# A change to a kernel

A Trainium2 kernel in raw Bass. Each change is traced through the code before it is run; then its result is given, and at the end why.

## The inputs

From the reference program:

~~~python
kernel_name = 'mk_xattn_seq_d4_seqx_r8_b01fb3'
~~~

The reference program's inputs, by name, type and shape:

~~~text
x: float32 [8, 256, 256]
ctx_2048: float32 [8, 64, 256]
mask_BxS2_bf1: bool [8, 64]
mask_Bx1xSxS2_ff0: float32 [8, 1, 256, 64]
L0_xattn_Wq: float32 [256, 256]
L0_xattn_Wk: float32 [256, 256]
L0_xattn_Wv: float32 [256, 256]
L0_xattn_Wo: float32 [256, 256]
L0_xattn_ln_gamma: float32 [256]
L0_xattn_ln_beta: float32 [256]
L0_xattn_gate: float32 [1]
L1_xattn_Wq: float32 [256, 256]
L1_xattn_bq: float32 [256]
L1_xattn_Wk: float32 [256, 64]
L1_xattn_bk: float32 [64]
L1_xattn_Wv: float32 [256, 64]
L1_xattn_bv: float32 [64]
L1_xattn_Wo: float32 [256, 256]
L1_xattn_bo: float32 [256]
L1_xattn_gamma: float32 [256]
L1_xattn_beta: float32 [256]
L2_xattn_ln1_w: float32 [256]
L2_xattn_ln1_b: float32 [256]
L2_xattn_q_w: float32 [256, 256]
L2_xattn_q_b: float32 [256]
L2_xattn_k_w: float32 [256, 256]
L2_xattn_k_b: float32 [256]
L2_xattn_v_w: float32 [256, 256]
L2_xattn_v_b: float32 [256]
L2_xattn_cproj_w: float32 [256, 256]
L2_xattn_cproj_b: float32 [256]
L2_xattn_ln2_w: float32 [256]
L2_xattn_ln2_b: float32 [256]
L2_xattn_fc_w: float32 [256, 1024]
L2_xattn_fc_b: float32 [1024]
L2_xattn_proj_w: float32 [1024, 256]
L2_xattn_proj_b: float32 [256]
L3_xattn_ln1_scale: float32 [256]
L3_xattn_ln1_offset: float32 [256]
L3_xattn_wq1: float32 [256, 2048]
L3_xattn_bq1: float32 [2048]
L3_xattn_wk1: float32 [256, 2048]
L3_xattn_bk1: float32 [2048]
L3_xattn_wv1: float32 [256, 2048]
L3_xattn_bv1: float32 [2048]
L3_xattn_wo1: float32 [2048, 256]
L3_xattn_bo1: float32 [256]
L3_xattn_bias_k1: float32 [1, 1, 16, 128]
L3_xattn_bias_v1: float32 [1, 1, 16, 128]
L3_xattn_ln2_scale: float32 [256]
L3_xattn_ln2_offset: float32 [256]
L3_xattn_wq2: float32 [256, 2048]
L3_xattn_bq2: float32 [2048]
L3_xattn_wk2: float32 [256, 2048]
L3_xattn_bk2: float32 [2048]
L3_xattn_wv2: float32 [256, 2048]
L3_xattn_bv2: float32 [2048]
L3_xattn_wo2: float32 [2048, 256]
L3_xattn_bo2: float32 [256]
L3_xattn_bias_k2: float32 [1, 1, 16, 128]
L3_xattn_bias_v2: float32 [1, 1, 16, 128]
L3_xattn_ln_mlp_scale: float32 [256]
L3_xattn_ln_mlp_offset: float32 [256]
L3_xattn_w_fc1: float32 [256, 1024]
L3_xattn_b_fc1: float32 [1024]
L3_xattn_w_fc2: float32 [1024, 256]
L3_xattn_b_fc2: float32 [256]
~~~

## The kernel

This version passes the check below. Parts that the changes do not touch are left out, as marked.

~~~python
from contextlib import ExitStack
import concourse.bass as bass
from concourse import mybir
F32 = mybir.dt.float32
F32R = mybir.dt.float32r
BF16 = mybir.dt.bfloat16
U8 = mybir.dt.uint8
ALU = mybir.AluOpType
ACT = mybir.ActivationFunctionType
X = mybir.AxisListType.X
P = 128
D = 256
DC = D // P
B, T, S = 8, 256, 64
TT = T // P
CTX = B * S
CN = CTX // P
H3, K3 = 16, 128
F = 4 * D
FC = F // P
GS = 1024
GH = GS // S
BANK = 512
# ... lines 24 to 33 left out
N_COLS = _n
ROWS = ["l1_bo", "l1_g", "l1_b", "l2_bo", "l2_pb", "l3_bo1", "l3_bo2", "l3_pb"]
ROWS_EARLY = 4
LOWEST = -3.3895313892515355e38
LAYERS = [
# ... lines 39 to 42 left out
UNITS = [(layer, b) for layer in range(3) for b in range(B)]
NU = len(UNITS)
FIRST = [0]
for _l, _b in UNITS:
    FIRST.append(FIRST[-1] + LAYERS[_l]["tiles"])
NK = FIRST[-1]
UNIT_OF = [u for u in range(NU) for _ in range(FIRST[u], FIRST[u + 1])]
def tiles_of(u):
    return [(k, (k - FIRST[u]) // 2, (k - FIRST[u]) % 2) for k in range(FIRST[u], FIRST[u + 1])]
# ... lines 52 to 55 left out
        self.engine, self.known = engine, {}
    def wait_ge(self, sem, value):
        if self.known.get(sem.name, 0) < value:
            self.known[sem.name] = value
            self.engine.wait_ge(sem, value)
def carve(region):
    at = 0
    def cut(*shape):
        nonlocal at
        n = 1
        for s in shape:
            n *= s
        assert at + n <= region.shape[1], "region full"
        v, at = region[:, at:at + n], at + n
        if len(shape) == 1:
            return v
        names = "abcd"[:len(shape)]
        return v.rearrange(f"p ({' '.join(names)}) -> p {' '.join(names)}", **dict(zip(names, shape)))
    return cut
def build(nc, A, out):
    with ExitStack() as ctx:
        def sb(name, shape, dt=F32):
            return ctx.enter_context(nc.sbuf_tensor(name, shape, dt))
        def sem(name):
            return ctx.enter_context(nc.semaphore(name))
        sc = [ctx.enter_context(nc.psum_tensor(f"scores{i}", [P, GS], F32)) for i in range(2)]
        work = [ctx.enter_context(nc.psum_tensor(f"work{i}", [P, BANK], F32)) for i in range(4)]
# ... lines 83 to 91 left out
        ctxT = sb("ctxT", [P, DC, CTX])
        cols = sb("cols", [P, N_COLS])
        rows_late = sb("rows_late", [P, len(ROWS) - ROWS_EARLY, D])
        ident = sb("ident", [P, P])
        minus_half = sb("minus_half", [P, CN])
        ones_bf = sb("ones_bf", [P, P], BF16)
# ... lines 98 to 110 left out
        mask_u8 = sb("mask_u8", [P, CTX], U8)
        cut = carve(w3)
        w_small = {f"l{i}_w{k}": cut(DC, D) for i in range(3) for k in "qkvo"}
        kT_small = [cut(DC, CTX) for _ in range(2)]
        kdiag = [cut(GS) for _ in range(4)]
        probsT = [cut(8, TT, P) for _ in range(2)]
        probsT.append(probsT_sb[:, :, :].rearrange("p (q t) n -> p q t n", t=TT))
        cut = carve(pair[0])
        ctx_region = cut(2 * CN * D)
        aT = cut(DC, CTX)
        mask_tok = cut(B * TT, S)
        rows_early = cut(ROWS_EARLY, D)
# ... lines 123 to 129 stand in the diff
        cut = carve(ctx_region)
        probs4 = cut(GS + H3)
        halves = cut(GH, S // 2)
# ... lines 133 to 138 stand in the diff
        recT_bufs = [cut(DC * T), cut(DC * T)]
        spread = [cut(TT, D) for _ in range(2)]
        quarters = [cut(GH, S // 4) for _ in range(2)]
        probs = [*probs_bufs, probs3, probs4]
        fixed = [act_bufs[:, i, :].rearrange("p (c t) -> p c t", c=DC) for i in range(4)]
        srcT = [fixed[0], fixed[1], more[0]]
        norm = [fixed[2], fixed[3], more[1]]
        at = pair_at[1] + 4 * (2 * DC * F + 2 * DC * T + 2 * FC * T)
# ... lines 147 to 159 left out
        cut = carve(pair[0][:, 2 * (n_kq + n_vo):])
        ln_rows = cut(2, 2, D)
        wq_products = cut(4, D)
        cut = carve(pair[1][:, 2 * (n_kq + n_vo) + 1536:])
# ... lines 164 to 177 left out
        at = pair_at[1] + 4 * (2 * DC * F + 2 * DC * T)
        m2_src = [parts_at("m2_src0", late_at, DC, T), parts_at("m2_src1", at + n_hid, DC, T)]
        cut = carve(hid_and_probs)
# ... lines 181 to 186 left out
        cut = carve(w3[:, 2 * WN:3 * WN])
        hid_whole = [cut(2, T) for _ in range(4)]
        def col(name, i=0, n=1):
            return cols[:, COL_AT[name] + i:COL_AT[name] + i + n]
        def row(name):
            i = ROWS.index(name)
            return rows_early[:, i, :] if i < ROWS_EARLY else rows_late[:, i - ROWS_EARLY, :]
        def xb(b):
# ... lines 195 to 201 stand in the diff
        names += [f"l3_w{k}_{g}" for k in "qkvo" for g in range(4)]
        s_in = {n: sem(f"in_{n}") for n in names}
        s_out = sem("s_out")
        pe_ctx, pe_key, pe_v, pe_x, pe_q = (sem(f"pe_{n}") for n in ("ctx", "key", "v", "x", "q"))
        pe_sc, pe_pT, pe_av, pe_rT, pe_wo, pe_bo = (sem(f"pe_{n}") for n in ("sc", "pT", "av", "rT", "wo", "bo"))
# ... lines 207 to 213 stand in the diff
        d_mask, d_diff, d_aT = (sem(f"d_{n}") for n in ("mask", "diff", "aT"))
        d_bn, d_agg, d_masked, d_norm = (sem(f"d_{n}") for n in ("bn", "agg", "masked", "norm"))
        d_max, d_seen, d_ts, d_rec, d_o, d_res, d_bo = (sem(f"d_{n}") for n in
                                                               ("max", "seen", "ts", "rec", "o", "res", "bo"))
        d_mT, d_mr, d_lT, d_bias, d_vT = (sem(f"d_{n}") for n in ("mT", "mr", "lT", "bias", "vT"))
        d_lmax, d_clamp, d_lsub, d_eb = (sem(f"d_{n}") for n in ("lmax", "clamp", "lsub", "eb"))
        d_rows, d_wt, d_wq, d_vs = (sem(f"d_{n}") for n in ("rows", "wt", "wq", "vs"))
        d_sum, d_den, d_lrec, d_lr = (sem(f"d_{n}") for n in ("sum", "den", "lrec", "lr"))
        d_wl, d_sl, d_hl, d_part = (sem(f"d_{n}") for n in ("wl", "sl", "hl", "part"))
        p_const, p_rstd, p_kd, p_half, p_sum, p_spr = (sem(f"p_{n}") for n in ("const", "rstd", "kd", "half", "sum", "spr"))
        p_xb, p_mul, p_l1, p_xm, p_xl, p_pr = (sem(f"p_{n}") for n in ("xb", "mul", "l1", "xm", "xl", "pr"))
        p_wg, p_zero, p_sub, p_var, p_shift, p_wl = (sem(f"p_{n}") for n in ("wg", "zero", "sub", "var", "shift", "wl"))
# ... lines 226 to 276 left out
        def late_tiles(u):
            return range(FIRST[u - 1] + LAYERS[UNITS[u - 1][0]]["tiles"] // 2, FIRST[u]) if 0 < u <= NU else range(0)
        def sync(e):
# ... lines 280 to 299 stand in the diff
            load("mask_tok", mask_tok, A["mask_tok"].rearrange("(n p) s -> p n s", p=P))
# ... lines 301 to 306 stand in the diff
                heads, ks = slice(4 * g, 4 * g + 4), slice(4 * g * K3, (4 * g + 4) * K3)
                for k, dst, part in (("k", w3_wk, ks), ("q", w3_wq, heads), ("v", w3_wv, ks), ("o", w3_wo, heads)):
                    if k not in which:
                        continue
                    src = A[f"l3_w{k}{a}"]
# ... lines 312 to 317 left out
            e.wait_ge(d_res, NU)
# ... lines 319 to 336 left out
            for b in range(B):
                e.wait_ge(d_mr, B + b + 1)
                nc.sync.dma_start(y[:, TT * b:TT * (b + 1), :], xb(b)).then_inc(s_out, 16)
            e.wait_ge(s_out, 16 * B)
        def tensor(e):
            e = Waits(e)
            mm, tr = nc.tensor.matmul, nc.tensor.transpose
# ... lines 344 to 348 left out
            def context(src, c, bank):
                for n in range(CN):
                    last = tr(bank[:, n * P:(n + 1) * P], src[:, n, c * P:(c + 1) * P], ident[:, :])
                last.then_inc(pe_ctx, 1)
            def keys(layer, o, bank):
                L = LAYERS[layer]
                e.wait_ge(s_in[f"l{layer}_wk"], 16)
# ... lines 356 to 362 stand in the diff
                last.then_inc(pe_key, 1)
            def output_bias(layer):
                e.wait_ge(s_in[f"l{layer}_wo"], 16)
                e.wait_ge(s_in["cols"], 16)
                e.wait_ge(a_key, 2 * layer + 1)
# ... lines 368 to 370 left out
                last.then_inc(pe_bo, 1)
            def values(u):
                layer, b = UNITS[u]
# ... lines 374 to 383 stand in the diff
                    for j in range(2):
                        last = mm(work[3][j * S:(j + 1) * S, 0:D], src[:, c, b * S:(b + 1) * S], w[:, c, :],
                                  start=(c == 0), stop=(c == DC - 1), skip_group_check=True)
# ... lines 387 to 401 stand in the diff
                    e.wait_ge(*NORMS["l2", b])
                    src = norm[b % 3]
                transposes(work[2], src).then_inc(pe_x, 1)
            def queries(u):
# ... lines 406 to 453 stand in the diff
                    e.wait_ge(a_pT, 2 * (k - 1) + half + 1)
                    for q in range(4):
                        last = tr(work[half][:, q * P:(q + 1) * P], probs[k % 4][:, (4 * half + q) * P:(4 * half + q + 1) * P],
                                  ident[:, :])
                    last.then_inc(pe_pT, 1)
            def reciprocals_transposed(u):
                e.wait_ge(*spread_done(u))
                e.wait_ge(a_vd, min(u + 3, NU))
                e.wait_ge(a_qT, min(u + 2, NU))
                if u + 1 < NU and 1 in (UNITS[u][0], UNITS[u + 1][0]):
                    e.wait_ge(a_qT, u + 3)
                if u == NU - 1:
                    e.wait_ge(d_mT, 2)
                for c in range(DC):
                    for t in range(TT):
                        last = tr(work[3][:, c * T + t * P:c * T + (t + 1) * P], spread[u % 2][:, t, c * P:(c + 1) * P],
                                  ident[:, :])
                last.then_inc(pe_rT, 1)
            def weighted(u):
# ... lines 473 to 479 stand in the diff
                    for i in range(2):
                        for r in range(4):
# ... lines 482 to 486 left out
            def output(u):
                layer, _ = UNITS[u]
                w = w_small[f"l{layer}_wo"]
                e.wait_ge(s_in[f"l{layer}_wo"], 16)
                e.wait_ge(d_o, u + 1)
                if layer == 1:
                    e.wait_ge(d_part, 9)
                    e.wait_ge(p_const, 6)
# ... lines 495 to 501 left out
            def next_layer(u):
                if u + 3 < NU and UNITS[u + 3][1] == 0:
                    layer = UNITS[u + 3][0]
                    e.wait_ge(d_res, u - 1)
                    keys(layer, 0, work[2])
                    e.wait_ge(a_qT, u + 1)
# ... lines 508 to 528 left out
            def hidden(b, f):
# ... lines 530 to 535 left out
                else:
                    e.wait_ge(d_seen, NK - 1 + f // 2)
# ... lines 538 to 543 left out
            def projected(b):
# ... lines 545 to 552 left out
                for t in range(TT):
                    for f in range(FC):
                        last = products(work[b % 2][:, t * D:(t + 1) * D],
# ... lines 556 to 575 stand in the diff
                    scores(*tiles_of(u)[0])
                    probs_transposed(late[0])
                    if len(late) == 2:
# ... lines 579 to 590 left out
                    scores(*tiles_of(u)[3])
                    probs_transposed(tiles[1])
# ... lines 593 to 618 stand in the diff
                        reciprocals_transposed(u - 1)
                        weighted(u - 1)
# ... lines 621 to 814 left out
            for j in STEPS:
                key, value, i = key_of(j), value_of(j), input_of(j)
# ... lines 817 to 849 left out
        def vector(e):
# ... lines 851 to 853 left out
            def ln_stats(what, src, tiles):
# ... lines 855 to 859 left out
                for t in range(tiles):
                    v.bn_stats(st[:, 12 * t:12 * t + 6], src[:, t, :]).then_inc(d_bn, 1)
# ... lines 862 to 872 left out
            def affine(bank, dst, gamma, beta, done):
                for c in range(DC):
                    v.tensor_scalar(dst[:, c, :], bank[:, c * T:(c + 1) * T], col(gamma, c), col(beta, c), ALU.mult,
                                    ALU.add).then_inc(done, 1)
            e.wait_ge(s_in["ctx"], 16)
            ln_stats("ctx", ctx_raw, CN)
# ... lines 879 to 886 stand in the diff
            for i, row_of in enumerate((slice(0, 1), slice(S, S + 1))):
                v.tensor_scalar(mask_row["l2"][row_of, :], mask_u8[row_of, :], -1.0, -LOWEST, ALU.add,
                                ALU.mult).then_inc(d_mask, 1)
            e.wait_ge(d_mask, 2)
            for row_of in (slice(0, 1), slice(S, S + 1)):
                v.tensor_scalar(mask_row["l0"][row_of, :], mask_row["l2"][row_of, :], -LOWEST, None,
                                ALU.mult).then_inc(d_mask, 1)
            def tile_max(k, g, t):
                u = UNIT_OF[k]
                layer, b = UNITS[u]
                if layer == 1 and t == 1 and k >= FIRST[B] + 2:
                    e.wait_ge(p_sub, (k - FIRST[B]) // 2)
# ... lines 899 to 901 left out
                e.wait_ge(pe_sc, k + 1)
                if layer == 1:
                    msk = mask_tok[:, TT * b + t, :].unsqueeze(1).broadcast_to([P, GH, S])
                    e.wait_ge(s_in["mask_tok"], 16)
# ... lines 906 to 912 left out
                    if t == 0:
                        last.then_inc(d_masked, 1)
                        e.wait_ge(d_masked, (k - FIRST[B]) // 2 + 1)
                    else:
                        last.then_inc(d_seen, 1)
                        e.wait_ge(d_seen, k + 1)
                    s3 = masked
                v.tensor_reduce(smax[k % 2][:, 0:GH], s3, X, ALU.max).then_inc(d_max, 1)
            def probs_free(k):
                if k >= 4:
# ... lines 923 to 929 stand in the diff
                bmax = smax[k % 2][:, 0:GH].unsqueeze(2).broadcast_to([P, GH, S])
                e.wait_ge(d_max, k + 1)
                probs_free(k)
                s3 = sc[k % 2][:, :].rearrange("p (h s) -> p h s", s=S)
                v.tensor_tensor(e3, s3, bmax, ALU.subtract).then_inc(d_seen, 1)
            def tile_sums(k):
# ... lines 936 to 938 left out
                v.tensor_reduce(sums[u % 2][:, k - FIRST[u], :], quarters[k % 2], X, ALU.add).then_inc(d_ts, 1)
            def unit_reciprocals(u):
                n = LAYERS[UNITS[u][0]]["tiles"]
                e.wait_ge(d_ts, FIRST[u + 1])
# ... lines 943 to 945 left out
            def unit_normal(u):
                e.wait_ge(pe_av, group_of(FIRST[u + 1]))
                e.wait_ge(a_rT, u + 1)
                e.wait_ge(pe_wo, u - 1)
                v.tensor_tensor(flat(oT_bufs[u % 2]), work[2][:, :], recT_bufs[u % 2], ALU.mult).then_inc(d_o, 1)
            def unit_residual(u):
                layer, b = UNITS[u]
                y3 = work[2][:, :].rearrange("p (t d) -> p t d", t=TT)
# ... lines 954 to 959 stand in the diff
                    if layer == 2:
                        e.wait_ge(p_xb, b + 1)
                    v.tensor_tensor(xb(b), y3, xb(b), ALU.add).then_inc(d_res, 1)
            def output_bias(layer):
                e.wait_ge(pe_bo, layer)
                e.wait_ge(s_in["rows_early"], 16)
                v.tensor_tensor(row(f"l{layer}_bo"), work[2][:, 0:D], row(f"l{layer}_bo"), ALU.add).then_inc(d_bo, 1)
            def bias_parted():
# ... lines 968 to 970 left out
                e.wait_ge(p_const, 6)
# ... lines 972 to 983 left out
            def mlp_stats(b):
                e.wait_ge(d_res, 2 * B + b + 1)
# ... lines 986 to 992 stand in the diff
            def mlp_weight_low(q):
                w, q = divmod(q, 4)
                n = mlp_raw.shape[2] // 4
                high, low = (flat(v)[:, q * n:(q + 1) * n] for v in (m2_w1, m2_w2)[w])
                e.wait_ge(a_wh, 4 * w + q + 1)
                v.tensor_tensor(low, mlp_raw[:, w, q * n:(q + 1) * n], high.bitcast(F32), ALU.subtract).then_inc(d_wl, 1)
            def mlp_affine(b):
                i = NU + b
                e.wait_ge(pe_mx, b + 1)
                if b < 3:
                    e.wait_ge(pe_q, i - 2)
# ... lines 1004 to 1006 left out
            def mlp_source_low(b):
                e.wait_ge(a_sh, b + 1)
                e.wait_ge(d_mT, 2 * b + 2)
                v.tensor_tensor(m2_src[b % 2][1], srcT[(NU + b) % 3], m2_src[b % 2][0].bitcast(F32), ALU.subtract).then_inc(d_sl, 1)
# ... lines 1011 to 1018 left out
            for a in "12":
                v.tensor_scalar(col(f"l3_bq{a}", 0, H3), col(f"l3_bq{a}", 0, H3), 1.0 / D, None,
                                ALU.mult).then_inc(d_diff, 1)
            for u in range(NU + 2):
# ... lines 1023 to 1025 left out
                late = late_tiles(u)
# ... lines 1027 to 1062 left out
                if ended[0] == 1:
                    e.wait_ge(d_res, u - 1)
# ... lines 1065 to 1079 left out
                if coming[0] == 2:
                    b = coming[1]
                    e.wait_ge(p_l1, b + 1)
                    ln_stats(("l2", b), xb(b), TT)
                if NU - 3 <= u < NU - 1:
# ... lines 1085 to 1093 stand in the diff
                    mlp_weight_low(q)
                if u == 5:
                    bias_parted()
# ... lines 1097 to 1102 left out
            def wq_sums(a, g):
# ... lines 1104 to 1106 left out
                e.wait_ge(s_in[f"l3_wq_{g}"], 16 * a)
# ... lines 1108 to 1120 left out
            def value_sums(a, q):
                e.wait_ge(s_in[f"l3_wo_{q}"], 16 * a)
# ... lines 1123 to 1187 left out
            def tile_shifted(j):
                pr, st = probs_l3[j % 3], smax[j % 2]
                e3, m = pr[:, 0:GS].rearrange("p (h s) -> p h s", s=S), st[:, 0:H3]
                s3 = sc[j % 2][:, :].rearrange("p (h s) -> p h s", s=S)
                e.wait_ge(pe_ls, j + 1)
                v.tensor_reduce(m, s3, X, ALU.max).then_inc(d_lmax, 1)
                e.wait_ge(d_lmax, j + 1)
                v.tensor_scalar(m, m, 0.0, None, ALU.max).then_inc(d_clamp, 1)
                e.wait_ge(d_clamp, j + 1)
                if j >= 3:
                    e.wait_ge(pe_lpT, 2 * (j - 3) + 2)
                v.tensor_tensor(e3, s3, m.unsqueeze(2).broadcast_to([P, H3, S]), ALU.subtract).then_inc(d_lsub, 1)
                v.tensor_scalar(pr[:, GS:GS + H3], m, -1.0, None, ALU.mult).then_inc(d_eb, 1)
# ... lines 1201 to 1290 left out
            mlp_residual(2 * B - 1)
        def scalar(e):
            e = Waits(e)
# ... lines 1294 to 1301 stand in the diff
                    for c in range(DC):
                        last = act(dst[:, c, :], work[2][:, c * T:(c + 1) * T], ACT.Identity, bias=col("l2_b1", c),
                                   scale=col("l2_g1", c))
                last.then_inc(a_sT, 1)
            def unit_queries(u):
                bq = LAYERS[UNITS[u][0]]["bq"]
                dst = qT_bufs[u % 3]
                e.wait_ge(pe_q, u + 1)
                if u >= 3:
                    e.wait_ge(pe_sc, FIRST[u - 2])
                if bq is None:
                    last = act(dst, work[3][:, :].rearrange("p (c t) -> p c t", c=DC), ACT.Copy)
                else:
                    for c in range(DC):
                        last = act(dst[:, c, :], work[3][:, c * T:(c + 1) * T], ACT.Identity, bias=col(bq, c))
                last.then_inc(a_qT, 1)
            def unit_keys(layer, o, bank):
# ... lines 1319 to 1321 left out
                if layer == 2:
                    e.wait_ge(p_kd, B)
                if bk is None:
                    act(dst, bank[:, :], ACT.Copy).then_inc(a_key, 1)
                else:
                    act(dst, bank[:, :], ACT.Identity, bias=col(bk, o)).then_inc(a_key, 1)
            def unit_values(u):
                layer, b = UNITS[u]
                hd, vd = LAYERS[layer]["hd"], vdiag[u % 3]
# ... lines 1331 to 1336 left out
                for h in range(2):
                    if layer == 1:
                        src = work[3][:, 0:D].rearrange("p (q e h m) -> p q e h m", e=2, h=2, m=8)[:, :, :, h, :]
                        dst = flat(vd).rearrange("p (q r m) -> p q r m", r=8, m=8)[:, :, h:8:6, :]
                    else:
                        src = work[3][:, 0:D].rearrange("p (q h m) -> p q h m", h=2, m=hd)[:, :, h, :]
# ... lines 1343 to 1345 left out
            def key_diagonal(u):
                layer, b = UNITS[u]
                kd = kdiag[u % 4].rearrange("p (c i s) -> p c i s", c=DC, s=S)
# ... lines 1349 to 1377 left out
            def reciprocals_spread(u):
                n, dst = LAYERS[UNITS[u][0]]["tiles"] // 2, spread[u % 2]
                hd = D // (GH * n)
# ... lines 1381 to 1386 left out
            def reciprocals_out(u):
                e.wait_ge(pe_rT, u + 1)
                e.wait_ge(d_o, u - 1)
                act(recT_bufs[u % 2], work[3][:, :], ACT.Copy).then_inc(a_rT, 1)
            def mlp_weight_high(q):
                w, q = divmod(q, 4)
                n = mlp_raw.shape[2] // 4
                e.wait_ge(s_in["l2_fc" if w == 0 else "l2_pr"], 16)
                e.wait_ge(pe_wo, 2 * B)
                act(flat((m2_w1, m2_w2)[w][0])[:, q * n:(q + 1) * n], mlp_raw[:, w, q * n:(q + 1) * n],
                    ACT.Copy).then_inc(a_wh, 1)
            def mlp_source_high(b):
# ... lines 1399 to 1405 left out
                act(m2_src[b % 2][0], srcT[(NU + b) % 3], ACT.Copy).then_inc(a_sh, 1)
            def next_layer(u):
                if u + 3 < NU and UNITS[u + 3][1] == 0:
                    for o in range(DC):
# ... lines 1410 to 1424 stand in the diff
                coming = UNITS[u + 3] if u + 3 < NU else (0, 0)
                if u > 0 and UNITS[u - 1][0] == 1:
                    exponentials(FIRST[u] - 1)
                if len(tiles) == 4:
# ... lines 1429 to 1444 left out
                    exponentials(tiles[2])
                    probs_out(tiles[1])
# ... lines 1447 to 1453 stand in the diff
                if len(late) == 2:
                    probs_out(late[0])
                    unit_values(u + 1)
                    exponentials(tiles[0])
                    probs_out(late[1])
# ... lines 1459 to 1468 stand in the diff
                        probs_out(k)
                    if tiles:
# ... lines 1471 to 1478 left out
                if u + 1 < NU and len(late) < 2:
                    unit_queries(u + 1)
                if u + 2 < NU and UNITS[u + 2][0] == 1:
                    key_diagonal(u + 2)
# ... lines 1483 to 1489 stand in the diff
            def mlp_hidden(b, f):
                e.wait_ge(pe_f1, 4 * b + f + 1)
# ... lines 1492 to 1505 left out
                act(m2_hid[b % 2][0][:, 2 * f:2 * f + 2, :], m2_whole[f], ACT.Copy).then_inc(a_hh, 1)
# ... lines 1507 to 1512 left out
            def slot_free(n, done, small):
                if n == 0:
                    e.wait_ge(d_res, NU)
# ... lines 1516 to 1530 left out
            def key_products(i):
                a, n, g = attention_of(i)
                at = slice(4 * g * S, (4 * g + 4) * S)
# ... lines 1534 to 1585 left out
            for j in STEPS:
                key, value = key_of(j), value_of(j)
# ... lines 1588 to 1611 left out
        def gpsimd(e):
            e = Waits(e)
            g = nc.gpsimd
            def rstd(what, tiles):
# ... lines 1616 to 1621 left out
                if what[0] in ("l1", "l2"):
                    g.tensor_scalar(per_tile[:, :, 11], per_tile[:, :, 6], -1.0, None, ALU.mult).then_inc(p_var, 1)
                    e.wait_ge(p_var, VARIANCES[what] + 1)
                    e.wait_ge(p_rstd, LN[what] + 1)
# ... lines 1626 to 1632 stand in the diff
                    e.wait_ge(pe_sc, FIRST[u - 3])
                g.tensor_tensor(kdiag[u % 4][:, 0:DC * n * S].rearrange("p (c i s) -> p c i s", c=DC, s=S),
                                kT_small[layer % 2][:, :, b * S:(b + 1) * S].unsqueeze(2).broadcast_to([P, DC, n, S]),
                                head_of_row[16].unsqueeze(1).unsqueeze(3).broadcast_to([P, DC, n, S]),
                                ALU.mult).then_inc(p_kd, 1)
            def reciprocals_spread(u):
                n, dst = LAYERS[UNITS[u][0]]["tiles"] // 2, spread[u % 2]
                hd = D // (GH * n)
                e.wait_ge(d_rec, u + 1)
                e.wait_ge(pe_rT, u - 1)
                for i in range(n):
                    last = g.tensor_copy(dst[:, :, i * GH * hd:(i + 1) * GH * hd].rearrange("p t (h d) -> p t h d", d=hd),
                                         recs[u % 2][:, 2 * i:2 * i + 2, :].unsqueeze(3).broadcast_to([P, TT, GH, hd]))
# ... lines 1646 to 1652 stand in the diff
                e.wait_ge(p_half, k + 1)
                e.wait_ge(d_ts, k - 1)
                g.tensor_tensor(quarters[k % 2], halves[:, :, 0:n // 2], halves[:, :, n // 2:n], ALU.add).then_inc(p_sum, 1)
            def tile_shifted(k):
                e3 = probs[k % 4][:, 0:GS].rearrange("p (h s) -> p h s", s=S)
                e.wait_ge(d_max, k + 1)
                g.tensor_tensor(e3, e3, smax[k % 2][:, 0:GH].unsqueeze(2).broadcast_to([P, GH, S]),
                                ALU.subtract).then_inc(p_sub, 1)
            def add_row(b, name, done):
                g.tensor_tensor(xb(b), xb(b), row(name).unsqueeze(1).broadcast_to([P, TT, D]), ALU.add).then_inc(done, 1)
# ... lines 1663 to 1667 left out
            def norm_affine(b):
                e.wait_ge(*NORMS["l1", b])
                g.tensor_tensor(xb(b), xb(b), row("l1_g").unsqueeze(1).broadcast_to([P, TT, D]), ALU.mult).then_inc(p_mul, 1)
                e.wait_ge(p_mul, b + 1)
                add_row(b, "l1_b", p_l1)
            def mlp_bias(b):
                e.wait_ge(*NORMS["m2", b])
                e.wait_ge(s_in["rows_late"], 16)
                add_row(b, "l2_pb", p_xm)
            g.memset(minus_half[:, :], -0.5).then_inc(p_const, 1)
            g.memset(ones[:, :], 1.0).then_inc(p_const, 1)
            g.memset(ones_bf[:, :], 1.0).then_inc(p_const, 1)
# ... lines 1680 to 1778 left out
def kernel(**inputs):
# ... lines 1780 to 1783 left out
    def rows_first(w):
        return np.ascontiguousarray(w.reshape(-1, P, w.shape[1]).transpose(1, 0, 2).reshape(P, -1))
    def per_group(w):
        w = w.reshape(-1, 8, 1, 8)
# ... lines 1788 to 1794 stand in the diff
        m = v[f"L0_xattn_{w}"].T
        a[f"l0_w{n}"] = rows_first(heads_placed(m) if n in "qk" else m)
# ... lines 1797 to 1817 left out
        elif n in ("l1_bk", "l1_bv"):
            c = per_group(v[f"L1_xattn_{n[3:]}"]).reshape(-1, P).T
        elif n in ("l2_bq", "l2_bk"):
# ... lines 1821 to 1828 left out
            "l3_pb": v["L3_xattn_b_fc2"]}
    a["rows"] = np.concatenate([rows[n].reshape(1, D) for n in ROWS], axis=0)
# ... lines 1831 to 1838 stand in the diff
    for n, arr in a.items():
        arrays[f"in_{n}"] = np.ascontiguousarray(arr)
# ... lines 1841 to 1845 left out
~~~

## The check

Each version is built for the chip and then run in the instruction-level simulator with its race detector on. The run must end, and the outputs must be finite and agree with the reference within bounds. A version can fail by a data race, a semaphore race, a deadlock, NaN or inf, wrong values, a read of memory that it has not written, or a refusal by the build. The simulator fills memory that was never written with NaN and refuses most reads of bytes that still belong to an earlier tile.

## Change 1, to the kernel above

~~~diff
--- before.py
+++ after.py
@@ -123,7 +123,7 @@
         vdiag = [cut(16, 32) for _ in range(3)]
         qT_bufs = [cut(DC, T) for _ in range(3)]
         oT_bufs = [cut(DC, T) for _ in range(2)]
-        head_of_row = {16: cut(4), 8: cut(8)}
+        head_of_row = {16: cut(2), 8: cut(8)}
         half_of_row = cut(32)
         cut = carve(ctx_region)
         ctx_raw, ctx_norm = cut(CN, D), cut(CN, D)
@@ -133,6 +133,7 @@
         cut = carve(pair[1])
         mlp_raw = cut(2, DC * F)
         more = [cut(DC, T) for _ in range(2)]
+        xT = mlp_raw.rearrange("p a (b c t) -> p (a b) c t", c=DC, t=T)
         hid_and_probs = cut(2 * FC * T)
         cut = carve(hid_and_probs)
         probs3 = cut(GS)
@@ -195,7 +196,7 @@
             return x[:, TT * b:TT * (b + 1), :]
         def flat(v):
             return v.rearrange("p a b -> p (a b)")
-        names = ["ctx", "ident", "cols", "head16", "head8", "half", "mask", "x0", "x1", "rows_early", "rows_late",
+        names = ["ctx", "ctxT", "ident", "cols", "head16", "head8", "half", "mask", "x", "xT0", "xT1", "rows_early", "rows_late",
                  "mask_tok", "l2_fc", "l2_pr", "l3_fc", "l3_pr"]
         names.append("ln_rows")
         names += [f"l{i}_w{k}" for i in range(3) for k in "qkvo"]
@@ -207,7 +208,7 @@
         pe_mx, pe_f1, pe_f2, pe_bias = (sem(f"pe_{n}") for n in ("mx", "f1", "f2", "bias"))
         pe_kp, pe_pk, pe_vp, pe_pv = (sem(f"pe_{n}") for n in ("kp", "pk", "vp", "pv"))
         pe_lx, pe_ls, pe_lpT, pe_lo = (sem(f"pe_{n}") for n in ("lx", "ls", "lpT", "lo"))
-        a_gate, a_ctxT, a_key, a_sT, a_qT = (sem(f"a_{n}") for n in ("gate", "ctxT", "key", "sT", "qT"))
+        a_gate, a_key, a_sT, a_qT = (sem(f"a_{n}") for n in ("gate", "key", "sT", "qT"))
         a_exp, a_pT, a_rT, a_vd, a_kd, a_norm = (sem(f"a_{n}") for n in ("exp", "pT", "rT", "vd", "kd", "norm"))
         a_lk, a_pk, a_lexp, a_lpT, a_pv = (sem(f"a_{n}") for n in ("lk", "pk", "lexp", "lpT", "pv"))
         a_wh, a_sh, a_g, a_hh, a_spr = (sem(f"a_{n}") for n in ("wh", "sh", "g", "hh", "spr"))
@@ -280,20 +281,22 @@
             e = Waits(e)
             def load(name, dst, src):
                 nc.sync.dma_start(dst, src).then_inc(s_in[name], 16)
-            x_tiles = A["x"].rearrange("(n p) d -> p n d", p=P)
             load("ctx", ctx_raw, A["ctx"].rearrange("(n p) d -> p n d", p=P))
+            load("l0_wq", w_small["l0_wq"], A["l0_wq"])
+            load("xT0", xT[:, 0:2, :, :], A["xT"][:, 0:2, :, :])
             load("ident", ident[:, :], A["ident"])
             load("cols", cols[:, :], A["cols"])
+            load("l0_wk", w_small["l0_wk"], A["l0_wk"])
             load("head16", head_of_row[16], A["head16"])
+            load("mask", mask_u8[0:1, :], A["mask"])
+            load("mask", mask_u8[S:S + 1, :], A["mask"])
+            load("l0_wv", w_small["l0_wv"], A["l0_wv"])
+            load("half", half_of_row, A["half"])
+            load("xT1", xT[:, 2:, :, :], A["xT"][:, 2:, :, :])
+            load("l0_wo", w_small["l0_wo"], A["l0_wo"])
+            load("x", x[:, :, :], A["x"].rearrange("(n p) d -> p n d", p=P))
             load("head8", head_of_row[8], A["head8"])
-            load("half", half_of_row, A["half"])
-            for k in "kvqo":
-                load(f"l0_w{k}", w_small[f"l0_w{k}"], A[f"l0_w{k}"])
-                if k == "k":
-                    load("mask", mask_u8[0:1, :], A["mask"])
-                    load("mask", mask_u8[S:S + 1, :], A["mask"])
-                    load("x0", x[:, 0:4, :], x_tiles[:, 0:4, :])
-            load("x1", x[:, 4:16, :], x_tiles[:, 4:16, :])
+            load("ctxT", ctxT[:, :, :], A["ctxT"])
             load("rows_early", rows_early, A["rows"][0:ROWS_EARLY, :].unsqueeze(0).broadcast_to([P, ROWS_EARLY, D]))
             load("rows_late", rows_late[:, :, :],
                  A["rows"][ROWS_EARLY:, :].unsqueeze(0).broadcast_to([P, len(ROWS) - ROWS_EARLY, D]))
@@ -301,6 +304,7 @@
             for i in (1, 2):
                 for k in "kvqo":
                     load(f"l{i}_w{k}", w_small[f"l{i}_w{k}"], A[f"l{i}_w{k}"])
+            e.wait_ge(pe_q, B)
             load("l2_fc", mlp_raw[:, 0, :], A["l2_fc"])
             load("l2_pr", mlp_raw[:, 1, :], A["l2_pr"])
             def load_w3(a, g, which):
@@ -356,7 +360,7 @@
                 if layer == 0:
                     e.wait_ge(d_aT, 2)
                 else:
-                    e.wait_ge(a_ctxT, 2)
+                    e.wait_ge(s_in["ctxT"], 16)
                 src, w = aT if layer == 0 else ctxT, w_small[f"{L['name']}_wk"]
                 for c in range(DC):
                     last = mm(bank[:, :], w[:, c, o * P:(o + 1) * P], src[:, c, :], start=(c == 0), stop=(c == DC - 1))
@@ -374,10 +378,11 @@
                 src, w = aT if layer == 0 else ctxT, w_small[f"l{layer}_wv"]
                 e.wait_ge(s_in[f"l{layer}_wv"], 16)
                 e.wait_ge(d_aT, 2)
-                e.wait_ge(a_ctxT, 2)
-                e.wait_ge(a_qT, u)
+                e.wait_ge(a_qT, max(u, 1))
                 e.wait_ge(a_rT, u - 2)
-                e.wait_ge(a_key, 2 * layer + 2)
+                if layer > 0:
+                    e.wait_ge(s_in["ctxT"], 16)
+                    e.wait_ge(a_key, 2 * layer + 2)
                 if b == 6 and layer == 0:
                     e.wait_ge(a_key, 2 * layer + 4)
                 for c in range(DC):
@@ -387,15 +392,11 @@
                 last.then_inc(pe_v, 1)
             def source(u):
                 layer, b = UNITS[u]
-                e.wait_ge(d_aT, 1)
                 e.wait_ge(d_res, u - 3)
-                e.wait_ge(a_sT, u)
+                e.wait_ge(a_sT, u - B)
                 if b == 7 and layer < 2:
                     e.wait_ge(d_bo, layer + 1)
-                if layer == 0:
-                    e.wait_ge(s_in["x0" if b < 2 else "x1"], 16)
-                    src = xb(b)
-                elif layer == 1:
+                if layer == 1:
                     e.wait_ge(d_res, u - B + 1)
                     src = xb(b)
                 else:
@@ -406,48 +407,59 @@
                 layer, _ = UNITS[u]
                 w = w_small[f"l{layer}_wq"]
                 e.wait_ge(s_in[f"l{layer}_wq"], 16)
-                e.wait_ge(a_sT, u + 1)
-                e.wait_ge(a_vd, u + 1)
+                if u < B:
+                    e.wait_ge(s_in["xT0" if u < 2 else "xT1"], 16)
+                    src = xT[:, u, :, :]
+                else:
+                    e.wait_ge(a_sT, u - B + 1)
+                    src = srcT[u % 3]
+                if u > 0:
+                    e.wait_ge(a_vd, u + 1)
                 if u < 2 or 1 not in (UNITS[u - 1][0], UNITS[u - 2][0]):
                     e.wait_ge(a_rT, u - 1)
                 if UNITS[u] == (1, 6):
                     e.wait_ge(a_key, 6)
                 for o in range(DC):
                     for c in range(DC):
-                        last = mm(work[3][:, o * T:(o + 1) * T], w[:, c, o * P:(o + 1) * P], srcT[u % 3][:, c, :],
+                        last = mm(work[3][:, o * T:(o + 1) * T], w[:, c, o * P:(o + 1) * P], src[:, c, :],
                                   start=(c == 0), stop=(c == DC - 1))
                 last.then_inc(pe_q, 1)
             def scores(k, g, t):
                 u = UNIT_OF[k]
+                qT, kd = qT_bufs[u % 3], kdiag[u % 4].rearrange("p (c n) -> p c n", c=DC)
+                e.wait_ge(a_qT, u + 1)
+                e.wait_ge(a_kd, UNITS[u][1] + 1)
+                e.wait_ge(d_seen, k - 1)
+                for j in range(2):
+                    at = slice(j * S, (j + 1) * S)
+                    last = mm(sc[k % 2][:, j * BANK:(j + 1) * BANK], qT[at, g, t * P:(t + 1) * P], kd[at, g, :],
+                              start=True, stop=True, skip_group_check=True)
+                last.then_inc(pe_sc, 1)
+            def masks(u):
                 layer, b = UNITS[u]
-                qT, n = qT_bufs[u % 3], 512 if layer == 1 else 256
-                kd = kdiag[u % 4][:, 0:2 * n].rearrange("p (c n) -> p c n", c=DC)
-                e.wait_ge(a_qT, u + 1)
-                if layer == 1:
-                    e.wait_ge(a_kd, b + 1)
-                else:
-                    e.wait_ge(p_kd, b + 1 if layer == 0 else B + b + 1)
-                e.wait_ge(d_seen, k - 1)
-                if layer != 1:
-                    e.wait_ge(d_mask, 4)
-                    e.wait_ge(p_const, 5)
-                if layer == 1:
+                e.wait_ge(d_mask, 4)
+                e.wait_ge(p_const, 5)
+                e.wait_ge(d_seen, FIRST[u])
+                for t in range(2):
                     for j in range(2):
                         at = slice(j * S, (j + 1) * S)
-                        last = mm(sc[k % 2][:, j * BANK:(j + 1) * BANK], qT[at, g, t * P:(t + 1) * P], kd[at, g, :],
-                                  start=True, stop=True, skip_group_check=True)
-                else:
-                    for j in range(2):
-                        at = slice(j * S, (j + 1) * S)
-                        mm(sc[k % 2][:, j * BANK:(j + 1) * BANK], ones_bf[at, :],
+                        mm(sc[t][:, j * BANK:(j + 1) * BANK], ones_bf[at, :],
                            mask_row[f"l{layer}"][at, b * S:(b + 1) * S].unsqueeze(1).broadcast_to([S, 8, S]),
                            start=True, stop=False, skip_group_check=True)
-                    for c in range(DC):
+            def both_scores(u, turn):
+                layer, b = UNITS[u]
+                qT, kd = qT_bufs[u % 3], kdiag[u % 4][:, 0:DC * 2 * S].rearrange("p (c n) -> p c n", c=DC)
+                e.wait_ge(a_qT, u + 1)
+                e.wait_ge(p_kd, b + 1 if layer == 0 else B + b + 1)
+                for c in range(DC):
+                    for t in range(2):
                         for j in range(2):
-                            at, to = slice(j * S, (j + 1) * S), j * BANK + c * n
-                            last = mm(sc[k % 2][:, to:to + n], qT[at, c, t * P:(t + 1) * P], kd[at, c, :], start=False,
+                            i = (turn + t) % 2
+                            at, to = slice(j * S + 32 * i, j * S + 32 * i + 32), j * BANK + (4 * c + 2 * i) * S
+                            last = mm(sc[t][:, to:to + 2 * S], qT[at, c, t * P:(t + 1) * P], kd[at, c, :], start=False,
                                       stop=True, skip_group_check=True)
-                last.then_inc(pe_sc, 1)
+                        if turn == 1 and c == DC - 1:
+                            last.then_inc(pe_sc, 1)
             def probs_transposed(k):
                 e.wait_ge(a_exp, k + 1)
                 for half in range(2):
@@ -473,7 +485,8 @@
                 layer, _ = UNITS[u]
                 e.wait_ge(a_pT, 2 * FIRST[u + 1])
                 e.wait_ge(a_vd, u + 1)
-                e.wait_ge(a_sT, min(u + 4, NU))
+                e.wait_ge(a_sT, min(u + 4, NU) - B)
+                e.wait_ge(d_res, u)
                 vd = vdiag[u % 3]
                 for g in range(LAYERS[layer]["tiles"] // 2):
                     pT = probsT[group_of(FIRST[u] + 2 * g) % 3]
@@ -556,20 +569,14 @@
                                         [v[:, f, t * P:(t + 1) * P] for v in m2_hid[b % 2]],
                                         [w[:, f, :] for w in m2_w2], f == 0, f == FC - 1)
                 last.then_inc(pe_f2, 1)
+            queries(0)
             e.wait_ge(s_in["ident"], 16)
-            e.wait_ge(s_in["ctx"], 16)
-            for c in range(DC):
-                context(ctx_raw, c, work[c])
             e.wait_ge(*NORMS["ctx"])
             for c in range(DC):
-                context(ctx_norm, c, work[2 + c])
+                context(ctx_norm, c, work[c])
             for o in range(DC):
-                e.wait_ge(a_ctxT, o + 1)
                 keys(0, o, work[o])
-            source(0)
             values(0)
-            queries(0)
-            source(1)
             for u in range(NU + 1):
                 tiles, late = [k for k, _, _ in tiles_of(u)] if u < NU else [], late_tiles(u)
                 if len(tiles) == 4:
@@ -593,26 +600,28 @@
                     continue
                 next_layer(u)
                 if tiles:
-                    scores(*tiles_of(u)[0])
+                    masks(u)
+                    both_scores(u, 0)
                 if len(late) == 2:
                     probs_transposed(late[0])
+                    both_scores(u, 1)
                     output(u - 2)
                     values(u + 1)
-                    scores(*tiles_of(u)[1])
                     probs_transposed(late[1])
                     source(u + 2)
                     queries(u + 1)
                     weighted(u - 1)
                     reciprocals_transposed(u - 1)
                 else:
-                    if u + 2 < NU:
-                        source(u + 2)
                     if u + 1 < NU:
                         values(u + 1)
+                        both_scores(u, 1)
+                    if B <= u + 2 < NU:
+                        source(u + 2)
                     for k in late:
                         probs_transposed(k)
-                    if tiles:
-                        scores(*tiles_of(u)[1])
+                    if u == NU - 1:
+                        both_scores(u, 1)
                     if u == NU:
                         hidden(0, 0)
                     if u > 0:
@@ -879,8 +888,8 @@
             ln_finish("ctx", ctx_raw, ctx_norm, CN)
             e.wait_ge(s_in["cols"], 16)
             for c in range(DC):
-                e.wait_ge(pe_ctx, DC + c + 1)
-                v.tensor_scalar(aT[:, c, :], work[2 + c][:, :], col("l0_g", c), col("l0_b", c), ALU.mult,
+                e.wait_ge(pe_ctx, c + 1)
+                v.tensor_scalar(aT[:, c, :], work[c][:, :], col("l0_g", c), col("l0_b", c), ALU.mult,
                                 ALU.add).then_inc(d_aT, 1)
             e.wait_ge(s_in["mask"], 32)
             e.wait_ge(p_const, 5)
@@ -923,7 +932,7 @@
                     e.wait_ge(pe_pT, 2 * (k - 4) + 2)
                     e.wait_ge(p_half, k - 3)
                 elif k == 3:
-                    e.wait_ge(pe_ctx, 2 * DC)
+                    e.wait_ge(pe_ctx, DC)
             def tile_shifted(k, g, t):
                 u = UNIT_OF[k]
                 e3 = probs[k % 4][:, 0:GS].rearrange("p (h s) -> p h s", s=S)
@@ -954,6 +963,7 @@
                 e.wait_ge(pe_wo, u + 1)
                 if layer == 0:
                     e.wait_ge(a_gate, 1)
+                    e.wait_ge(s_in["x"], 16)
                     v.scalar_tensor_tensor(out=xb(b), in0=y3, scalar=tanh_gate[:, 0:1], in1=xb(b), op0=ALU.mult,
                                            op1=ALU.add).then_inc(d_res, 1)
                 else:
@@ -986,7 +996,7 @@
                 ln_stats(("m2", b), xb(b), TT)
             def mlp_norm(b):
                 if b < 3:
-                    e.wait_ge(pe_x, 2 * B + 6 + b)
+                    e.wait_ge(pe_x, B + 6 + b)
                 else:
                     e.wait_ge(pe_mx, b - 2)
                 ln_finish(("m2", b), xb(b), norm[(B + b) % 3], TT)
@@ -1085,9 +1095,10 @@
                     mlp_norm(u - NU + 3)
                 if tiles and len(late) < 2:
                     tile_max(*tiles[1])
-                    tile_shifted(*tiles[1])
                 if 0 < u <= NU:
                     unit_normal(u - 1)
+                if tiles and len(late) < 2:
+                    tile_shifted(*tiles[1])
                 if tiles:
                     tile_sums(tiles[0][0])
                 for q in mlp_pieces(u - 1):
@@ -1294,8 +1305,9 @@
             act = nc.scalar.activation
             def unit_source(u):
                 dst = srcT[u % 3]
-                e.wait_ge(pe_x, u + 1)
-                e.wait_ge(pe_q, u - 2)
+                e.wait_ge(pe_x, u - B + 1)
+                if u >= B + 3:
+                    e.wait_ge(pe_q, u - 2)
                 if UNITS[u][0] < 2:
                     last = act(dst, work[2][:, :].rearrange("p (c t) -> p c t", c=DC), ACT.Copy)
                 else:
@@ -1410,15 +1422,10 @@
                         unit_keys(UNITS[u + 3][0], o, work[2 + o])
             e.wait_ge(s_in["cols"], 16)
             act(tanh_gate[:, :], col("gate"), ACT.Tanh).then_inc(a_gate, 1)
-            for c in range(DC):
-                e.wait_ge(pe_ctx, c + 1)
-                act(ctxT[:, c, :], work[c][:, :], ACT.Copy).then_inc(a_ctxT, 1)
+            unit_queries(0)
             for o in range(DC):
                 unit_keys(0, o, work[o])
-            unit_source(0)
             unit_values(0)
-            unit_queries(0)
-            unit_source(1)
             for u in range(NU + 1):
                 tiles, late = [k for k, _, _ in tiles_of(u)] if u < NU else [], late_tiles(u)
                 ended = UNITS[u - 2] if u >= 2 else (0, 0)
@@ -1447,7 +1454,7 @@
                     if coming[0] == 2:
                         b = coming[1]
                         if b >= 3:
-                            e.wait_ge(pe_x, 2 * B + b - 2)
+                            e.wait_ge(pe_x, B + b - 2)
                         ln_finish(("l2", b), xb(b), norm[b % 3])
                     continue
                 next_layer(u)
@@ -1459,10 +1466,10 @@
                     unit_source(u + 2)
                     unit_queries(u + 1)
                 else:
-                    if u + 2 < NU:
-                        unit_source(u + 2)
                     if u + 1 < NU:
                         unit_values(u + 1)
+                    if B <= u + 2 < NU:
+                        unit_source(u + 2)
                     if u == NU:
                         mlp_source_high(0)
                     for k in late:
@@ -1483,7 +1490,7 @@
                 if coming[0] == 2:
                     b = coming[1]
                     if b >= 3:
-                        e.wait_ge(pe_x, 2 * B + b - 2)
+                        e.wait_ge(pe_x, B + b - 2)
                     ln_finish(("l2", b), xb(b), norm[b % 3])
                 for q in mlp_pieces(u):
                     mlp_weight_high(q)
@@ -1626,7 +1633,7 @@
                     g.tensor_tensor(per_tile[:, :, 10], per_tile[:, :, 11], per_tile[:, :, 9], ALU.mult).then_inc(p_shift, 1)
             def key_diagonal(u):
                 layer, b = UNITS[u]
-                n = 4
+                n = 2
                 e.wait_ge(a_key, 2 * layer + 2)
                 e.wait_ge(s_in["head16"], 16)
                 if u >= 4:
@@ -1646,7 +1653,7 @@
                 last.then_inc(p_spr, 1)
             def tile_sums(k):
                 e3, n = probs[k % 4][:, 0:GS].rearrange("p (h s) -> p h s", s=S), S // 2
-                e.wait_ge(pe_ctx, 2 * DC)
+                e.wait_ge(pe_ctx, DC)
                 e.wait_ge(p_sum, k)
                 e.wait_ge(a_exp, k + 1)
                 g.tensor_tensor(halves, e3[:, :, 0:n], e3[:, :, n:S], ALU.add).then_inc(p_half, 1)
@@ -1788,7 +1795,8 @@
         return np.broadcast_to(w, (w.shape[0], 8, 4, 8)).reshape(w.shape[0], D)
     def heads_placed(w):
         return w.reshape(-1, 2, 2, 64).swapaxes(1, 2).reshape(w.shape)
-    a = {"x": v["x"].reshape(B * T, D), "ctx": v["ctx_2048"].reshape(CTX, D),
+    a = {"x": v["x"].reshape(B * T, D), "xT": v["x"].reshape(B, T, DC, P).transpose(3, 0, 2, 1),
+         "ctxT": v["ctx_2048"].reshape(CTX, DC, P).transpose(2, 1, 0), "ctx": v["ctx_2048"].reshape(CTX, D),
          "mask": v["mask_BxS2_bf1"].view(np.uint8).reshape(1, CTX),
          "mask_tok": v["mask_Bx1xSxS2_ff0"].reshape(B * T, S)}
     for n, w in (("q", "Wq"), ("k", "Wk"), ("v", "Wv"), ("o", "Wo")):
@@ -1831,8 +1839,8 @@
     a["ln_rows"] = np.stack([v[f"L3_xattn_ln{i}_{n}"] for n in ("scale", "offset") for i in "12"])
     a["ident"] = np.eye(P, dtype=np.float32)
     at = np.arange(P)
-    for hd in (16, 8):
-        a[f"head{hd}"] = (at[:, None] % S // hd == np.arange(S // hd)[None, :]).astype(np.float32)
+    for hd, n in ((16, 2), (8, 8)):
+        a[f"head{hd}"] = (at[:, None] % (n * hd) // hd == np.arange(n)[None, :]).astype(np.float32)
     a["half"] = (at[:, None] // S == np.arange(32)[None, :] // 16).astype(np.float32)
     nc = bacc.Bacc("TRN2", target_bir_lowering=False, num_devices=1)
     arrays, args = {}, {}
~~~

### Trace

1. The diff, hunk by hunk.
 - `head_of_row[16]` shrinks from `cut(4)` to `cut(2)`.
 - New view `xT` over `mlp_raw`.
 - Semaphore names: `ctxT`, `x`, `xT0`, `xT1` added, `x0`, `x1` removed; `a_ctxT` is gone.
 - `sync`: loads are reordered; `xT` and `ctxT` come by DMA; `e.wait_ge(pe_q, B)` stands before the `mlp_raw` loads.
 - `keys`: waits for `s_in["ctxT"]`.
 - `values`: `a_qT` wait is `max(u, 1)`; the `a_key` wait holds only for layers above 0.
 - `source`: layers 1 and 2 only; `a_sT` is counted from unit B.
 - `queries`: reads `xT` for u < 8; the `a_vd` wait is under `if u > 0`.
 - `scores` splits into layer-1 `scores`, `masks` and `both_scores` (32-row matmuls, banks of `sc[0]`, `sc[1]`).
 - `weighted`: `a_sT` shifted, `d_res` wait added.
 - Tensor prologue: `queries(0)`, two contexts into `work[0..1]`, keys, `values(0)`. The loop body is reordered.
 - `vector`: `pe_ctx` counts, the `s_in["x"]` wait, `pe_x` counts, `unit_normal` before `tile_shifted`.
 - `scalar`: matching order and counts.
 - `gpsimd`: `n = 2`, `pe_ctx` at DC.
 - Host: arrays `xT`, `ctxT`, and head masks of width 2.

2. `xT` shape and life. `mlp_raw` is [P, 2, 2048]; splitting 2048 by c=2, t=256 gives b=4, so eight units result. Host `xT` is `reshape(B, T, DC, P).transpose(3, 0, 2, 1)`, that is [P, B, DC, T], which matches. Could `l2_fc` overwrite it too early? The load follows `pe_q` >= 8, the completion of `queries(7)`, the last `xT` reader. Matmuls complete in program order by the Trainium skill's TensorE page, so this closes.

3. `ctxT`: host [P, DC, CTX] equals the tensor's shape. Its visible readers are `keys` for layers above 0 and `values` under `if layer > 0`, both with `s_in["ctxT"]` at 16. Layer 0 reads `aT`, behind `d_aT` at 2. Closed.

4. Context banks. `context(ctx_norm, c, work[c])` increments `pe_ctx` to 1 and 2; the vector engine waits for c+1 and reads `work[c]`. `keys(0, o, work[o])` waits for `d_aT` 2, after both reads. `halves` and `probs4` reuse the context region after `pe_ctx` 2, when `ctx_norm`, and before it `ctx_raw`, have been consumed. Closed.

5. Key diagonal with n=2. The head mask is 1 where `at % 32 // 16` equals the column. `both_scores` takes rows `j*64+32*i` to +32 and columns `j*BANK + (4*c+2*i)*64`, 128 wide. The pairs i=0,1 and c=0,1 cover all 512 columns once per bank over the two turns. `masks` starts each bank with `start=True` over 8*64=512 columns, so later `start=False` products add. Closed for the sums.

6. Row tiles in one bank. In turn 0 bank (t=0, j=0) takes rows 0-31; in turn 1 it takes rows 32-63. Can they be in flight together? For u=0 `values(1)`, a product over 128 rows, lies between the turns. In the `len(late) == 2` branch, and at u=23, transposes over 128 rows lie between. Those occupy every row group. The masks' 64-row products precede the 32-row ones on overlapping row groups, though whether the overlap is modelled is not stated. This remains a small risk.

7. `masks(u)` waits for `d_seen` at FIRST[u]. For u=1 that is 2: the shift of tile 1, issued by the vector engine in its iteration 0. `tile_shifted` now follows `unit_normal(u-1)`, which needs `weighted(u-1)`, issued by the tensor engine in iteration u, before `masks(u+1)`. The tensor side makes no cycle. The scalar lines 1471 to 1478 that place `reciprocals_out` are left out, so that part is undecided.

8. `weighted(u-1)` waits for `d_res` u-1, the value `source(u+2)` used to wait for in the same iteration. `a_sT` at `min(u+4, NU) - B` matches sources counted from unit 8; values of 0 or less are skipped by `Waits`. Closed.

9. `d_bo`. Old `source(7)` waited for `d_bo` 1 before `weighted(4)` rewrote `work[2]`. `source(7)` is no longer called. The remaining order depends on where the vector engine calls `output_bias` relative to `unit_reciprocals(4)`, in omitted lines. Undecided.

10. `work[3]` in the prologue. Four users are traced.
 - `queries(0)` writes `work[3]`, increments `pe_q` to 1, with no `a_vd` wait because u is 0.
 - Scalar `unit_queries(0)` reads it and raises `a_qT` to 1.
 - `values(0)` waits for `a_qT` `max(0, 1)` = 1, then writes `work[3][..., 0:D]`, `pe_v` 1.
 - Scalar does `unit_keys(0, 0)`, `unit_keys(0, 1)`, then `unit_values(0)`, which reads `work[3][:, 0:D]` into `vdiag[0]`.

 The next writer is in tensor iteration 0. `late_tiles(0)` is empty, so the `else` branch runs: `masks(0)`, `both_scores(0, 0)`, then `values(1)`. What holds `values(1)` behind the read by `unit_values(0)`?

11. Waits of `values(1)`: `s_in["l0_wv"]` 16, `d_aT` 2, `a_qT` `max(1, 1)` = 1, `a_rT` -1 (skipped). `a_key` is skipped for layer 0, and b is 1. None is `a_vd`. `a_qT` 1 was raised before `values(0)` even began. The old order was `values(0)`, `queries(0)` with `a_vd` 1, then `values(1)` with `a_qT` 1; that `a_qT` carried the read of `unit_values(0)`. The swap cuts this chain.

12. Indirect chains to `values(1)`. `masks(0)` waits for `d_mask` 4, `p_const` 5 and `d_seen` 0: mask and constant work only. `both_scores(0, 0)` waits for `a_qT` 1 and `p_kd` 1. `key_diagonal(0)` waits for `a_key` 2 and `head16`; `a_key` 2 comes from `unit_keys(0, 1)`, issued by scalar before `unit_values(0)`. So it proves nothing about that read. `next_layer(0)` does nothing under its visible guard, since `UNITS[3][1]` is 3. The suspicion stands: `values(1)` writes the bank and columns that `unit_values(0)` reads, with no order between them. The Trainium skill's PSUM page says a TensorE write and a ScalarE access to one bank and quadrant together are a collision.

13. Later trips. `queries(1)` waits for `a_vd` 2, and `values(2)` waits for `a_qT` 2, so the chain is whole again from u=2. The hole is the single trip of `values(1)`.

14. Residual: `s_in["x"]` at 16 precedes the first visible use of `xb`. Closed for visible readers.

15. Weighing. The missing order on `work[3]` between `unit_values(0)` and `values(1)` rests on printed lines and occurs in the first iteration, before the undecided points of steps 7 and 9. The forecast is a data race in PSUM between a tensor write and a scalar read.

Verdict before the run: it fails with a data race (chance of passing: 6 in 100).

### Result

The version failed with a data race.

~~~text
PsumBankConflict: PSUM bank conflict (core 0): PE WRITE(work3) and the earlier Activation READ(work3) both use PSUM bank 7, partitions 0-31, and nothing orders them: the earlier instruction is Activation instruction #6 and engine PE is only synchronized with Activation instructions through #4.
Prior Instruction I-8549 : ACT Activation out=[dt.float32@pair0_set+5136:[[10240, 128], [32, 8], [1, 16]]] in=[dt.float32@work3_set+16:[[512, 128], [32, 8], [1, 16]], 0, dt.float32@pair0_set+9242:[[10240, 128], [1, 1]], 0] func=ActivationFunctionType.Copy  update:S[a_vd]++1
Current Instruction I-218 :  PE Matmult out=[dt.float32@work3_set:[[512, 64], [1, 256]]] in=[dt.float32@w3_set+1024:[[16384, 128], [1, 256]], dt.float32@pair0_set+2112:[[10240, 128], [1, 64]]] start_tensor_calc=True stop_tensor_calc=False tile_size=(128, 64) tile_position=(0, 0) 
~~~

## Trying a fix

Steps 10 to 12 found this fault. PE's write of `work3`, I-218, is the first product of `values(1)`; the earlier Activation read at `work3_set+16`, I-8549 and instruction #6, is in `unit_values(0)`, while PE is synchronized only through #4. `values` must wait for `a_vd` at `u`; step 9's lost `d_bo` wait goes into `weighted(4)`.

~~~diff
--- before.py
+++ after.py
@@ -380,4 +380,5 @@
                 e.wait_ge(d_aT, 2)
                 e.wait_ge(a_qT, max(u, 1))
+                e.wait_ge(a_vd, u)
                 e.wait_ge(a_rT, u - 2)
                 if layer > 0:
@@ -488,4 +489,6 @@
                 e.wait_ge(a_sT, min(u + 4, NU) - B)
                 e.wait_ge(d_res, u)
+                if u == 4:
+                    e.wait_ge(d_bo, 1)
                 vd = vdiag[u % 3]
                 for g in range(LAYERS[layer]["tiles"] // 2):
~~~

`a_vd` at 1 covers both reads of `unit_values(0)`, which of PE's work needs only the earlier `values(0)`, so no cycle is visible; from u=2 the count is already known through `queries(u - 1)`. The old `source(7)` waited for `d_bo` at 1 before `weighted(4)`, so the vector side likely raises it before `unit_normal(4)`. A hidden fault remains possible in the reordered units, in the 32-row products sharing a bank, or at the omitted lines. Chance of passing: 66 in 100.

The patched version failed with a data race.

~~~text
PsumBankConflict: PSUM bank conflict (core 0): PE WRITE(scores0) and the earlier PE WRITE(scores0) both use PSUM bank 0, partitions 0-31, and nothing orders them: the earlier instruction is PE instruction #29 and engine PE is only synchronized with PE instructions through #20. PSUM collision: two Tensor Engine matmuls from different row tiles (stationary operands at SBUF partitions 0 and 32, tiling mode 32x128) write the same PSUM bank quadrant (partitions 0-127 and 0-127) without ordering. The PE array runs different row tiles of one tiling mode concurrently; on trn2 this is NRT error 1004 (PSUM_COLLISION) at 4 or more fp32 columns per matmul and silently wrong sums at 1-2 columns. Order the two with a semaphore wait, or put them on different banks. (neuron-cc's scheduler fences such pairs, in a pass concourse does not run; Tile serializes the accesses to each PSUM bank.)
[cut]
~~~

### A second try, on top of the first

The first fault is gone, and another that it hid shows. `queries(0)`, two `context` calls, `keys` and `values(0)` make PE instructions #1 to #20. `masks(0)` is #21 to #24, `both_scores(0, 0)` is #25 to #32, and #29 is its c=1, t=0, j=0 product on rows 0-31 of `scores0`. The first product of `both_scores(0, 1)` takes rows 32-63 into that same bank. `a_vd` at 1 proves only `values(0)`, hence #20. The 128-row products of `values(1)`, on which step 6 relied, are no order to the check, and the message, cut at its end, asks for a wait or other banks. The split by `turn` set this off. One increment after turn 0, awaited before turn 1, covers all four banks and keeps the layout.

~~~diff
--- before.py
+++ after.py
@@ -209,4 +209,5 @@
         pe_kp, pe_pk, pe_vp, pe_pv = (sem(f"pe_{n}") for n in ("kp", "pk", "vp", "pv"))
         pe_lx, pe_ls, pe_lpT, pe_lo = (sem(f"pe_{n}") for n in ("lx", "ls", "lpT", "lo"))
+        pe_turn = sem("pe_turn")
         a_gate, a_key, a_sT, a_qT = (sem(f"a_{n}") for n in ("gate", "key", "sT", "qT"))
         a_exp, a_pT, a_rT, a_vd, a_kd, a_norm = (sem(f"a_{n}") for n in ("exp", "pT", "rT", "vd", "kd", "norm"))
@@ -453,4 +454,6 @@
                 e.wait_ge(a_qT, u + 1)
                 e.wait_ge(p_kd, b + 1 if layer == 0 else B + b + 1)
+                if turn == 1:
+                    e.wait_ge(pe_turn, b + 1 if layer == 0 else B + b + 1)
                 for c in range(DC):
                     for t in range(2):
@@ -462,4 +465,6 @@
                         if turn == 1 and c == DC - 1:
                             last.then_inc(pe_sc, 1)
+                if turn == 0:
+                    last.then_inc(pe_turn, 1)
             def probs_transposed(k):
                 e.wait_ge(a_exp, k + 1)
~~~

Turn 0 of a unit always comes before its turn 1 on PE, so the wait cannot close a cycle. Its counts run 1 to 8 in layer 0 and 9 to 16 in layer 2. Within one turn each bank keeps one row tile, and `masks` waits for `d_seen` before it reuses the banks. The extra semaphore is a small risk; the later reordered units, especially around the layer changes and the omitted lines, have not been reached yet and weigh more. Chance of passing: 66 in 100.

The patched version passed the check.

The run confirms that the check accepts both orders, `a_vd` for `work[3]` and `pe_turn` between the turns; the patched version was not run on a chip. The patch orders both reported pairs and keeps the split by `turn`. No run shows whether a chip would let the two turns overlap across the 128-row products between them. The `d_bo` wait in `weighted(4)` is a guess at left-out lines, and its need is not proven.

## Why change 1 failed

Before the change, `queries(0)` waited for `a_vd` 1, and `values(1)` waited for `a_qT` 1, which scalar raised only after `unit_values(0)`. That chain protected `work[3]`.

The deciding rule is in the message and in the Trainium skill's PSUM page: a TensorE write and a ScalarE access to one bank and quadrant must be ordered. A chip could raise `PSUM_COLLISION` or read wrong values if the two overlap (not run).

The second fault falls under the same page's rule for two TensorE writes: products from different row tiles of one tiling mode may not write one bank and quadrant at once, and software has to order them.

The trace in hindsight. The forecast was right, by the right cause. Steps 10 to 12 decided it. Step 13 also holds: from u = 2 the chain through `a_vd` and `a_qT` is whole.

Step 6 named the row-tile overlap but rated it a small risk, leaning on the 128-row work between the turns. The second run refused exactly that pair, and the patched version, with `pe_turn`, passed.

Steps 7 and 9 rested on left-out lines. The check objects to nothing at the place of step 7 in the patched version, whose printed lines there the repair leaves alone. For step 9 the patched version adds a `d_bo` wait, so these runs do not show whether the order was there without it. None of this says anything about a chip.

To carry over. When a prologue swaps two producers that share a PSUM bank, recheck for the first trips which reader each surviving semaphore value still proves finished: an unchanged wait such as `a_qT` 1 can stop covering the read it once carried. When products into one bank and quadrant are split over row tiles of one tiling mode, order the tiles with a semaphore wait or give them different banks; the check does not take the work that lies between them as an order.
